# A change to a kernel

A Trainium2 kernel in raw Bass. Each change is traced through the code before it is run; then its result is given, and at the end why.

## The inputs

The reference program's inputs, by name, type and shape:

~~~text
x: float32 [6250, 96]
src: int32 [200000]
dst: int32 [200000]
edge_attr_96: float32 [200000, 96]
L0_gnn_W: float32 [96, 96]
L0_gnn_att_src: float32 [96]
L0_gnn_att_dst: float32 [96]
L0_gnn_bias: float32 [96]
L1_gnn_W_pre: float32 [96, 96]
L1_gnn_b_pre: float32 [96]
L1_gnn_W1: float32 [96, 96]
L1_gnn_b1: float32 [96]
L1_gnn_W2: float32 [96, 96]
L1_gnn_b2: float32 [96]
~~~

## The kernel

This version passes the check below. Parts that the changes do not touch are left out, as marked.

~~~python
from contextlib import ExitStack
import concourse.bass as bass
from concourse import mybir
FP32 = mybir.dt.float32
# ... lines 5 to 10 stand in the diff
P = 128
TILES = 8
SLOTS = 5
RING = 3
WIN = 72
SLIM = 40
SLIM_ROUNDS = 19
FAR = 2.0 ** 50
NEG = -1e30
SLOPE = 0.2
EPS = 1e-5
CB = 4
BOOKED = 5
# ... lines 24 to 29 stand in the diff
    GE = P * TILES
    GROUPS = -(-E // GE)
    ROUNDS = (GROUPS - 1) // SLOTS
    LAST = GROUPS - 1
    LAST_E = E - LAST * GE
    LAST_T = next(t for t in range(1, TILES + 1) if LAST_E % t == 0 and LAST_E // t <= P)
    assert LAST == ROUNDS * SLOTS and LAST_T == TILES // 2
# ... lines 37 to 39 left out
    CHUNKS = -(-N // CN)
    LAST_N = N - (CHUNKS - 1) * CN
    assert LAST_N <= P and CHUNKS % RING == 1
    FULL = N // P
    NP = CHUNKS * CN
    assert NP >= N + WIN
# ... lines 46 to 49 left out
    assert SLIM_G <= TG <= P and 1 < SLIM_ROUNDS < ROUNDS and EVEN < TG - 1
# ... lines 51 to 54 left out
    assert REST_B == CB == 4
    HALF = REST_B // 2
    HALVES = ((0, HALF), (HALF, REST_B))
    LAST_P = (N - FULL * P) // 16 * 16
    assert 0 < LAST_P < N - FULL * P
    STORED = 16 * (MCHUNKS + 5)
    DUE = 16
    assert MCHUNKS < DUE
    MAXW = -(-(N - 1) // SLIM)
    BITS = N.bit_length()
    ctx = ExitStack()
    with ctx:
        def sb(name, shape, dt=FP32):
            return ctx.enter_context(nc.sbuf_tensor(name, shape, dt))
        def sem(name):
            return ctx.enter_context(nc.semaphore(name))
        def sems(name, n):
# ... lines 72 to 77 stand in the diff
        acc = sb("acc", [D1, NP])
        x1 = sb("x1", [P, NP // P, D2])
        src_i = sb("src_i", [P, SLOTS, TILES], INT32)
        src_last = sb("src_last", [P, LAST_T], INT32)
        src_next = sb("src_next", [P, SLOTS, TILES], INT32)
        dst_i = sb("dst_i", [P, SLOTS, TILES], INT32)
        rows = sb("rows", [P, SLOTS, TILES * D2])
        attr = sb("attr", [P, SLOTS, TILES * D])
# ... lines 86 to 97 left out
        no_node = sb("no_node", [P, TILES], INT32)
# ... lines 99 to 126 left out
        rden = sb("rden", [P, 1, CB])
        bst = sb("bst", [P, CB, 6])
        mv = sb("mv", [P, 1, 2 * CB])
        var = sb("var", [P, 2, CB])
# ... lines 131 to 136 stand in the diff
        high = sb("high", [TG, 2])
        steps_i = sb("steps_i", [TG, 2, MAXW], INT32)
        more = sb("more", [TG, 2, MAXW])
        extra = sb("extra", [TG, 2])
# ... lines 141 to 143 left out
        win_tab = sb("win_tab", [1, 3, GROUPS + 1], INT32)
        group_no = sb("group_no", [TG, 2], INT32)
        chunk_end = sb("chunk_end", [TG, MCHUNKS], INT32)
# ... lines 147 to 149 left out
        ready = onehot[0:1, :, :].rearrange("p s n -> p (s n)")[:, 0:ROUNDS * MCHUNKS]\
            .rearrange("p (r c) -> p r c", c=MCHUNKS)
        ready_n = sb("ready_n", [1, ROUNDS + 2])
        due_tab = sb("due_tab", [1, ROUNDS + 1], INT32)
# ... lines 154 to 157 left out
        assert max(b - a for a, b in zip(PIECE, PIECE[1:])) <= PART and ERA % HOTS == 0 and HC >= BOOKED * P
        key_i = sb("key_i", [P, NB], INT32)
# ... lines 160 to 164 left out
        assert at_got + BOOKED * D <= 2 * NP
        h32 = node[:, 0:at_tab].rearrange("p (a d) -> p a d", d=D)
        tab = node[:, at_tab:at_src].bitcast(BF16).rearrange("p (a k d) -> p a k d", k=3, d=D)
        src_all = node[:, at_src:at_src16].bitcast(INT32)
        src16 = node[:, at_src16:at_got].bitcast(INT16).rearrange("p (r e) -> p r e", r=3)
        got = node[:, at_got:at_got + BOOKED * D].rearrange("p (u d) -> p u d", d=D)
        pair = ctx.enter_context(nc.psum_tensor("pair", [P, 2, 512], FP32))
# ... lines 172 to 174 left out
        assert AT_SCORE < CHUNKS - 1
        parts = [(0, 1), (1, 2), (2, 4), (4, 6), (6, 8), (8, CHUNKS - 1)]
        s_x = sems("s_x", len(parts) + 1)
        s_w0 = sem("s_w0")
        s_last = sem("s_last")
        s_w = sem("s_w")
        s_dsts = sem("s_dsts")
        s_const = sem("s_const")
# ... lines 183 to 185 left out
        s_line = sem("s_line")
        s_begun = sem("s_begun")
        s_since = sem("s_since")
        s_tab0 = sem("s_tab0")
# ... lines 190 to 225 left out
        class Edge:
            def __init__(self, n):
                self.src = sems(f"e{n}_src", SLOTS)
                self.dst = sems(f"e{n}_dst", SLOTS)
                self.attr = sems(f"e{n}_attr", SLOTS)
                self.rows = sems(f"e{n}_rows", SLOTS)
# ... lines 232 to 261 left out
        e0, e1 = Edge(0), Edge(1)
        t0, tx = Top("t0"), Top("tx")
        x0_acc, x1_acc = sem("x0_acc"), sem("x1_acc")
        x0_v, x1_v = sem("x0_v"), sem("x1_v")
        e0_far = sem("e0_far")
        e0_part = sem("e0_part")
# ... lines 268 to 273 stand in the diff
        def p_slope(w, n=TILES):
            return pair[:, 0:n // (TILES // 2), 0:TILES // 2 * w].rearrange("p h (j n) -> p h j n", n=w)
        p_node, p_node2 = bank[6], bank[7]
        p_half, p_half2, p_half3 = (bank[6], bank[7]), (bank[5], bank[2]), (bank[0], bank[1])
        p_line = bank[7][0:1, 0:2 * GROUPS]
# ... lines 279 to 282 left out
        p_attr = pair.rearrange("p h n -> p (h n)")[:, 0:TILES * D]
        p_dst1 = pair.rearrange("p h n -> p (h n)")[:, TILES * D:TILES * D + TILES]
        assert SLOTS <= 5 and MN + WIN <= 512
        def place0(u, it):
            return rows_next[:, u, :] if second(it) else rows[:, u, :]
        def rows0(u, it):
            return place0(u, it).rearrange("p (j d) -> p j d", j=TILES)
        def rows1(u):
            return rows[:, u, 0:TILES * D].rearrange("p (j d) -> p j d", j=TILES)
        def tiles_of(g):
            return LAST_T if g is LAST else TILES
# ... lines 294 to 305 left out
        def first(it):
            return isinstance(it, int) and it == 0
        def second(it):
            return isinstance(it, int) and it == 1
        def x_here(eng, c):
            for i, (a, b) in enumerate(parts):
                if a <= c < b:
                    eng.wait_ge(s_x[i], 16)
            if c == CHUNKS - 1:
                eng.wait_ge(s_x[-1], 16)
        def groups(eng, body, after_round=None, alone=0):
            def one(it, w, then):
                for u in range(SLOTS):
                    body(it * SLOTS + u, it, u, (w,) * (SLOTS - u) + (then,) * (u + 1))
                if after_round:
                    after_round(it)
            for it in range(alone):
                one(it, SLIM, SLIM)
            with eng.Fori(alone, SLIM_ROUNDS - 1) as it:
                one(it, SLIM, SLIM)
            one(SLIM_ROUNDS - 1, SLIM, WIN)
            with eng.Fori(SLIM_ROUNDS, ROUNDS - 1) as it:
                one(it, WIN, WIN)
            one(ROUNDS - 1, WIN, WIN)
            return body(LAST, ROUNDS, 0, (WIN,))
        def named(it, u, ws):
            return f"{u}_{ws[0]}_{isinstance(it, int)}_{it is ROUNDS}_{first(it)}_{second(it)}"
        due_regs = {}
        def due_chunks(eng, k):
            return eng.value_load(due_tab[0:1, bass.ds(k, 1)], min_val=0, max_val=(MCHUNKS + 1) * DUE)
        def due(eng, k, body, packed=None):
            if packed is None:
                packed = due_chunks(eng, k)
            with eng.If((packed & (DUE - 1)) > 0):
                if eng not in due_regs:
                    due_regs[eng] = eng.alloc_register("due"), eng.alloc_register("chunk")
                n_reg, chunk_reg = due_regs[eng]
                eng.reg_alu(n_reg, packed, DUE - 1, ALU.bitwise_and)
                eng.reg_alu(chunk_reg, packed, DUE.bit_length() - 1, ALU.logical_shift_right)
                with eng.Fori(0, eng.snap(n_reg, min_val=0, max_val=MCHUNKS)):
                    body(eng.snap(chunk_reg, min_val=0, max_val=MCHUNKS - 1))
                    eng.reg_add(chunk_reg, chunk_reg, 1)
        def rest(eng, body, last, packed=None):
            due(eng, ROUNDS, body, packed)
            last(MCHUNKS)
        def cols(half):
            return slice(half[0] * P, half[1] * P)
        def nodes(c, blocks):
            return bass.ds(c * MN, blocks * P)
        def every_chunk(*stages):
            for t in range(-max(lead for lead, _ in stages), CHUNKS):
                for lead, body in stages:
                    c = t + lead
                    if 0 <= c < CHUNKS:
                        body(c, c % RING, c // RING)
        def gathered(g, it):
# ... lines 362 to 374 stand in the diff
        def fetching(it):
            return it is not ROUNDS and it is not ROUNDS - 1
        MARKED = ((0, 1), (2, 3), (4,), (5, 6), (7,))
        FETCHED = ((0, 1), (2, 3), (4,), (5,), (6, 7))
        def piece(c):
            return slice(PIECE[c], PIECE[c + 1])
        class Steps:
            def __init__(self, eng, s, base, most):
                self.eng, self.s, self.base, self.n, self.most = eng, s, base, 0, most
            def step(self, ins):
                self.n += 1
                assert self.n <= self.most
                ins.then_inc(self.s, 1)
            def wait(self, n=None):
                self.eng.wait_ge(self.s, self.base + (n or self.n))
# ... lines 390 to 392 left out
            def done(self):
                assert self.n == self.most
        block = ctx.enter_context(nc.Block())
        @block.sync
        def _(sp):
            def indices(to, of, u, landed):
                sp.dma_start(to[:, u, :], of[u * GE:(u + 1) * GE].rearrange("(p j) -> p j", j=TILES)).then_inc(landed, 16)
            indices(src_i, src, 0, e0.src[0])
            sp.dma_start(w0x[0:D, 0:D], w0).then_inc(s_w0, 16)
            sp.dma_start(att[:, 0:1], att_src.rearrange("(d a) -> d a", a=1)).then_inc(s_w0, 16)
            sp.dma_start(att[:, 1:2], att_dst.rearrange("(d a) -> d a", a=1)).then_inc(s_w0, 16)
            for i, (a, b) in enumerate(parts[:-1]):
                if i == 3:
                    for u in range(1, SLOTS):
                        indices(src_i, src, u, e0.src[u])
                sp.dma_start(x1[:, a * CB:b * CB, 0:D], x[a * CN:b * CN, :].rearrange("(b p) d -> p b d", p=P))\
                    .then_inc(s_x[i], 16)
            sp.wait_ge(s_fill, 1)
            sp.dma_start(x1[0:LAST_N, (CHUNKS - 1) * CB, 0:D], x[(CHUNKS - 1) * CN:N, :]).then_inc(s_x[-1], 16)
            for u in range(SLOTS):
                indices(dst_i, dst, u, e0.dst[u])
            for u in range(SLOTS):
                sp.wait_ge(e0.src[u], 16)
                sp.dma_start(src_next[:, u, :],
                             src[(SLOTS + u) * GE:(SLOTS + u + 1) * GE].rearrange("(p j) -> p j", j=TILES))\
                    .then_inc(e0.src[u], 16)
# ... lines 419 to 422 left out
            sp.dma_start(b1s[:, :], b1.rearrange("(d a) -> d a", a=1)).then_inc(s_w, 16)
            sp.dma_start(b2s[:, :], b2.rearrange("(d a) -> d a", a=1)).then_inc(s_w, 16)
            sp.dma_start(w0x[D:D1, 0:D], bias0.rearrange("(a d) -> a d", a=1)).then_inc(s_w, 16)
            sp.wait_ge(s_fill, 2)
# ... lines 427 to 432 stand in the diff
                    sp.dma_start(table0[bass.ds(c * CN, CN), :].rearrange("(b p) d -> p b d", p=P),
                                 x1[:, bass.ds(c * CB, CB), :]).then_inc(a_st, 16)
                sp.wait_ge(a_row, CHUNKS)
                sp.dma_start(table0[(CHUNKS - 1) * CN:N, :], x1[0:LAST_N, (CHUNKS - 1) * CB, :]).then_inc(a_st, 16)
            def load_edges(e, attrs):
                def body(g, it, u, ws):
                    n, t = (LAST_E, LAST_T) if g is LAST else (GE, TILES)
                    m = n // t
                    sp.wait_ge(e.free, g + 1)
                    if first(it) and not attrs:
                        return
                    if g is LAST:
                        sp.dma_start(dst_i[:, u, :], no_node[:, :]).then_inc(e.pad, 16)
                        sp.wait_ge(e.pad, 16)
                    elif attrs or not second(it):
                        sp.dma_start(src_i[0:m, u, 0:t], src[bass.ds(g * GE, n)].rearrange("(p j) -> p j", j=t))\
                            .then_inc(e.src[u], 16)
                    sp.dma_start(dst_i[0:m, u, 0:t], dst[bass.ds(g * GE, n)].rearrange("(p j) -> p j", j=t))\
                        .then_inc(e.dst[u], 16)
                    if attrs:
                        sp.dma_start(attr[0:m, u, 0:t * D],
# ... lines 454 to 473 stand in the diff
                    at = ((it + (it is not ROUNDS - 1)) * SLOTS + k) * GE + P * (TILES - 1)
                    sp.dma_start(src_all[:, k * P:(k + 1) * P],
                                 src[bass.ds(at, P)].rearrange("(p e) -> p e", p=1).broadcast_to([P, P]))\
                        .then_inc(g_src, 16)
# ... lines 478 to 480 left out
            def store_end(dram, stored):
                for a, b in ((0, LAST_P), (LAST_P, N - FULL * P)):
                    sp.dma_start(dram[FULL * P + a:FULL * P + b, :], by_block(rowt[:, 0, :])[a:b, REST_B - 1, :])\
                        .then_inc(stored, 16)
            def load_table(c):
# ... lines 486 to 488 left out
                sp.dma_start(h32[:, a:full, :], table1[a * P:full * P, :].rearrange("(a p) d -> p a d", p=P))\
                    .then_inc(landed, 16)
                if full < b:
                    sp.dma_start(h32[0:N - FULL * P, FULL, :], table1[FULL * P:N, :]).then_inc(landed, 16)
# ... lines 493 to 503 stand in the diff
                    sp.wait_ge(m_g, MCHUNKS + 2)
                    store_end(table1, m_st)
                    load_booked_src(it)
                if first(it) and u == SLOTS - 1:
                    sp.wait_ge(h_zero, 1)
                    sp.wait_ge(m_st, STORED)
# ... lines 510 to 518 stand in the diff
            store_end(out, f_st)
        @block.gpsimd
        def _(pool):
            pool.memset(ident[:, :], 0.0).then_inc(s_const, 1)
            pool.wait_ge(s_const, 1)
            pool.affine_select(out=ident[:, :], in_=ident[:, :], compare_op=ALU.not_equal, fill=1.0,
                               base=0, pattern=[[-1, P]], channel_multiplier=1).then_inc(s_const, 1)
            pool.iota(group_no[:, :], pattern=[[SLIM_G, 2]], base=1, channel_multiplier=1)
            pool.iota(chunk_end[:, :], pattern=[[MN, MCHUNKS]], base=MN, channel_multiplier=0)
            pool.iota(steps_i[:, 0, :], pattern=[[SLIM, MAXW]], base=SLIM, channel_multiplier=0)
            pool.iota(steps_i[:, 1, :], pattern=[[WIN, MAXW]], base=WIN, channel_multiplier=0).then_inc(s_const, 1)
            pool.iota(key_i[:, :], pattern=[[P, NB]], base=0, channel_multiplier=1)
            pool.iota(iota[:, 0:CN], pattern=[[1, CN]], base=0, channel_multiplier=0).then_inc(s_const, 1)
            pool.wait_ge(s_const, 4)
# ... lines 533 to 539 stand in the diff
                                                    bass.IndirectOffsetOnAxis(ap=src_last[:, j:j + 1], axis=0))\
                                .then_inc(e.rows[u], 16)
                        return
                    pool.wait_ge(e.src[u], 16 * (it + 1))
                    pool.sem_inc(g_go, 1)
                    if e is e0 and first(it):
                        for j in range(TILES):
                            pool.indirect_dma_start(rows0(u, it)[:, j, 0:D], None, x,
                                                    bass.IndirectOffsetOnAxis(ap=src_i[:, u, j:j + 1], axis=0))\
                                .then_inc(e.rows[u], 16)
# ... lines 550 to 553 left out
                    if e is e0 and second(it):
                        pool.wait_ge(e.rows[u], 16 * TILES)
                        for j in range(TILES):
                            pool.indirect_dma_start(rows_next[:, u, j * width:(j + 1) * width], None, table,
# ... lines 558 to 564 stand in the diff
                return body
            groups(pool, gather(e0, table0, D2), alone=2)
            pool.wait_ge(m_st, STORED)
            groups(pool, gather(e1, table1, D), alone=1)
        @block.scalar
        def _(act):
            for k, n in ((0, TG), (1, TG - 1)):
                for a, b in ((0, EVEN), (EVEN, n)):
                    act.dma_start(dsts[a:b, k, :],
                                  dst[(k * SLIM_G + a) * GE:(k * SLIM_G + b) * GE].rearrange("(p e) -> p e", e=GE))\
                        .then_inc(s_dsts, 16)
            tail = E - LAST * GE
            rep = 64
            assert (GE - tail) % rep == 0 and tail >= rep
            act.dma_start(dsts[TG - 1:TG, 1, 0:tail], dst[LAST * GE:E].rearrange("(p e) -> p e", p=1))\
                .then_inc(s_dsts, 16)
            act.dma_start(dsts[TG - 1:TG, 1, tail:GE].rearrange("p (a b) -> p a b", b=rep),
                          dst[E - rep:E].rearrange("(p a b) -> p a b", p=1, a=1)
                          .broadcast_to([1, (GE - tail) // rep, rep])).then_inc(s_dsts, 16)
            a, b = parts[-1]
            act.dma_start(x1[:, a * CB:b * CB, 0:D], x[a * CN:b * CN, :].rearrange("(b p) d -> p b d", p=P))\
                .then_inc(s_x[len(parts) - 1], 16)
            act.wait_ge(s_const, 4)
            for c in range(1, CHUNKS):
                last = act.activation(iota[:, columns(c)], iota[:, 0:CN], ACT.Copy, bias=float(c * CN))
            last.then_inc(s_const, 1)
            def turned(c, u, r):
                act.wait_ge(a_t, c + 1)
                act.activation(acc[0:D, columns(c)], bank[6][0:D, :], ACT.Copy).then_inc(a_tc, 1)
            def columns0(c, u, r):
                act.wait_ge(a_col, c + 1)
                act.activation(adst[:, columns(c)], bank[u][:, :], ACT.Copy)
# ... lines 597 to 602 stand in the diff
                act.reg_alu(act_lo[u], first, (1 << BITS) - 1, ALU.bitwise_and)
                lo = act.snap(act_lo[u], min_val=0, max_val=N - 1)
                act.wait_ge(e0.dst[u], 16 * (it + 1))
                act.activation(far_dst[:, u, :], dst_i[:, u, :], ACT.Copy, scale=-FAR).then_inc(e0_far, 1)
                act.wait_ge(e0_far, g + 1)
                for j in range(tiles_of(g)):
                    last = act.activation(wide(onehot[:, u, :], w)[:, j, :], iota[:, bass.ds(lo, w)], ACT.Square,
                                          scale=FAR, bias=far_dst[:, u, j:j + 1])
                last.then_inc(t0.away, 1)
            def given(g, it, u, w):
                lo = act.snap(act_lo[u], min_val=0, max_val=N - 1)
                act.wait_ge(t0.shift, g + 1)
                act.activation(p_dst[:, 0:w], adst[:, bass.ds(lo, w)], ACT.Copy)
                if first(it):
                    act.wait_ge(e0_score, g + 1)
                else:
                    act.wait_ge(e0.rows[u], gathered(g, it))
                act.activation(p_src, rows0(u, it)[:, :, D1], ACT.Copy).then_inc(t0.given, 1)
            def weights(g, it, u, ws):
                w = ws[0]
                if g is not LAST and u > 0:
                    away(g + 1, it + (u + 1) // SLOTS, (u + 1) % SLOTS, ws[1])
                act.wait_ge(t0.shift, g + 2)
                act.activation(p_slope(w, tiles_of(g)), by_half(score[:, :], w, tiles_of(g)), ACT.Copy, scale=SLOPE).then_inc(t0.slope, 1)
                act.wait_ge(t0.newp, g + 1)
                act.activation(p_newp[:, 0:w], newp[:, 0:w], ACT.Copy).then_inc(t0.newpb, 1)
                if g is not LAST:
# ... lines 630 to 635 left out
                act.activation(onehot[:, u, 0:tiles_of(g) * w], score[:, 0:tiles_of(g) * w], ACT.Exp).then_inc(t0.w, 1)
                further = act.value_load(win_tab[0:1, 1, bass.ds(g, 1)], min_val=0, max_val=MAXW)
                with act.If(further > 0):
                    before = act.value_load(win_tab[0:1, 2, bass.ds(g, 1)], min_val=0, max_val=GROUPS * MAXW)
# ... lines 640 to 643 left out
                if u == SLOTS - 1 and it is not ROUNDS - 1:
                    away(g + 2, it + 1, 1, ws[2])
            act.wait_ge(s_const, 5)
# ... lines 647 to 649 left out
            def middle(c, blocks=MB):
                table_for(ACT.Tanh, 0)
                act.wait_ge(m_rden, c + 1)
                for b in range(blocks):
                    last = act.activation(rowu[:, 0, b * D:(b + 1) * D], p_node[:, b * D1:b * D1 + D], ACT.Tanh,
                                          scale=rden[:, 0, b:b + 1])
# ... lines 656 to 660 left out
                act.activation(x1[:, bass.ds(c * MB, blocks), 0:D], by_block(xs[:, 0, :])[:, 0:blocks, :], ACT.Copy)
                act.wait_ge(m_x1t, c + 1)
                act.activation(colw[0:D, 0, 0:blocks * P], p_node2[0:D, 0:blocks * P], ACT.Copy).then_inc(m_colw, 1)
                act.wait_ge(m_colw, c + 1)
                act.activation(acc[0:D, nodes(c, blocks)], colw[0:D, 0, 0:blocks * P], ACT.Copy).then_inc(m_acc, 1)
# ... lines 666 to 670 left out
                store(table1, c, m_st)
# ... lines 672 to 677 left out
            def middle_last(c):
                table_for(ACT.Tanh, 0)
                for k, (a, b) in enumerate(HALVES):
                    act.wait_ge(m_rden, c + 1 + k)
                    for i in range(a, b):
                        last = act.activation(rowu[:, 0, i * D:(i + 1) * D],
                                              p_half[k][:, (i - a) * D1:(i - a) * D1 + D], ACT.Tanh,
                                              scale=rden[:, 0, i:i + 1])
# ... lines 686 to 689 left out
                for k, (a, b) in enumerate(HALVES):
                    act.wait_ge(m_x1t, c + 1 + k)
                    act.activation(colw[0:D, 0, cols((a, b))], p_half[k][0:D, 0:HALF * P], ACT.Copy).then_inc(m_colw, 1)
                table_for(ACT.Gelu, 2)
                for k, (a, b) in enumerate(HALVES):
# ... lines 695 to 699 left out
                store_third(table1, m_st)
                act.wait_ge(m_colw, c + 2)
                act.activation(acc[0:D, nodes(c, REST_B)], colw[0:D, 0, 0:REST_B * P], ACT.Copy).then_inc(m_acc, 1)
                act.activation(x1[:, bass.ds(c * MB, REST_B), 0:D], by_block(xs[:, 0, :]), ACT.Copy)
            act.sem_inc(t0.w, 1)
            act.sem_inc(m_st, 16)
            act.sem_inc(f_st, 16)
            act.sem_inc(t0.shift, 1)
# ... lines 708 to 714 left out
            groups(act, weights, middle_due, alone=2)
# ... lines 716 to 730 left out
            def final_last(c):
                table_for(ACT.Gelu, 2)
                for k, (a, b) in enumerate(HALVES):
# ... lines 734 to 736 left out
                for k, (a, b) in enumerate(HALVES):
# ... lines 738 to 746 left out
            def feed(g, it, u):
                act.wait_ge(e1_msg, g + 1)
                act.wait_ge(e1.dst[u], loaded1(it, u))
                act.activation(p_dst1, dst_i[:, u, :], ACT.Copy)
                act.wait_ge(e1.attr[u], loaded1(it, u))
                act.activation(p_attr, attr[:, u, :], ACT.Copy).then_inc(e1_fed, 1)
            def shorten_src(it):
                act.wait_ge(g_src, 16 * BOOKED * (it + 1))
                if not first(it):
                    act.wait_ge(g_hot, it * ERA)
                act.activation(src16[:, :, 0:ROW3], src_all.rearrange("p (r e) -> p r e", r=3), ACT.Copy)\
                    .then_inc(g_src16, 1)
            def ahead(g, it, u, ws):
                if first(it):
                    if u == 0:
                        shorten_src(it)
                    for c in MARKED[u]:
                        act.wait_ge(h_in[min(c, ERA - 2)], 16 if c < ERA - 2 else 48)
                        act.activation(tab[:, piece(c), 0, :], h32[:, piece(c), :], ACT.Copy).then_inc(h_hi, 1)
                        act.wait_ge(h_rest, c + 1)
# ... lines 767 to 772 stand in the diff
                    shorten_src(it + 1)
            act.sem_inc(e1_msg, 1)
            act.sem_inc(g_src16, 1)
            act.wait_ge(h_zero, 1)
            feed(0, 0, 0)
            groups(act, ahead, final_due, alone=1)
# ... lines 779 to 781 left out
        def _(pe):
            pe.wait_ge(s_w0, 16 * 3)
            pe.wait_ge(s_const, 2)
# ... lines 785 to 803 left out
            def lines(c, u, r):
                if c == AT_LINES:
                    pe.wait_ge(s_tab0, 1)
                    for k, n in enumerate(TAB_G):
# ... lines 808 to 811 left out
                    pe.transpose(p_begun, begun[:, :, :].rearrange("p c k -> p (c k)"), ident[0:TG, 0:TG])\
                        .then_inc(s_line, 1)
                if c == AT_WINDOWS + 1:
                    pe.wait_ge(s_begun, 1)
# ... lines 816 to 831 left out
            def attend(g, it, u, ws):
                w = ws[0]
                further = pe.value_load(win_tab[0:1, 1, bass.ds(g, 1)], min_val=0, max_val=MAXW)
                with pe.If(further > 0):
                    before = pe.value_load(win_tab[0:1, 2, bass.ds(g, 1)], min_val=0, max_val=GROUPS * MAXW)
# ... lines 837 to 843 left out
                if g is LAST:
# ... lines 845 to 868 left out
            groups(pe, attend, alone=2)
            def unread(n):
                for _ in range(n):
                    pe.matmul(bank[0][:, 0:P], ident[:, :], ones[:, 0:P], start=True, stop=True)
            def middle_last(c):
                for k, (a, b) in enumerate(HALVES):
# ... lines 875 to 880 left out
                for k, (a, b) in enumerate(HALVES):
# ... lines 882 to 886 left out
                for k, (a, b) in enumerate(HALVES):
# ... lines 888 to 894 left out
            pe.matmul(p_acc1, zeros[:, 0:D], zeros[:, 0:WIN], start=True, stop=True).then_inc(e1.acc, 1)
# ... lines 896 to 900 left out
            def fetch(it, c):
                pe.wait_ge(g_hot, it * ERA + c + 1)
                if first(it):
# ... lines 904 to 906 left out
                for i, a in enumerate(range(PIECE[c], PIECE[c + 1])):
                    for t in range(BOOKED):
# ... lines 909 to 923 left out
            def gather_sum(g, it, u, ws):
                w = ws[0]
                if g is LAST:
                    unread(10)
                elif it is ROUNDS - 1 and u == SLOTS - 1:
                    pe.wait_ge(g_out, (ROUNDS - 1) * 2 + 1)
                    unread(12)
                pe.wait_ge(e1_hot, g + 1)
                pe.wait_ge(e1_msg, g + 2)
                pe.wait_ge(e1.free, g + SLOTS)
                window1(p_acc1, onehot[:, u, :], u, e1.acc, w, tiles_of(g))
                further = pe.value_load(win_tab[0:1, 1, bass.ds(g, 1)], min_val=0, max_val=MAXW)
# ... lines 936 to 947 left out
            pe.wait_ge(e1.free, GROUPS + SLOTS)
# ... lines 949 to 966 left out
        def _(v):
            v.sem_inc(e0.free, SLOTS - 1)
            v.sem_inc(e1.free, SLOTS - 1)
            v.sem_inc(a_peak, RING)
            v.memset(x1[:, N // P:NP // P, 0:D], 0.0).then_inc(s_fill, 1)
# ... lines 972 to 984 left out
            v.wait_ge(s_w0, 16 * 3)
# ... lines 986 to 996 left out
            def rows_made(c, u, r):
                x_here(v, c)
                chunk = x1[:, bass.ds(c * CB, CB), :]
                v.tensor_tensor(by_block(rowu[:, u, :]), chunk[:, :, 0:D],
                                w0src[:, None, :].broadcast_to([P, CB, D]), ALU.mult).then_inc(a_v, 1)
# ... lines 1002 to 1004 left out
            def score_column(u):
                v.wait_ge(e0.rows[u], 16 * TILES)
# ... lines 1007 to 1010 left out
            def spans():
                v.wait_ge(s_dsts, 16 * 6)
                v.wait_ge(s_const, 3)
# ... lines 1014 to 1025 left out
                v.tensor_reduce(extra[:, :], more[:, :, :], AX.X, ALU.add).then_inc(s_tab0, 1)
# ... lines 1027 to 1032 left out
            def windows_made():
                v.wait_ge(s_line, 1)
                v.tensor_reduce(begun_col[:, :], p_begun, AX.X, ALU.max)
                v.tensor_copy(line[:, :, :].rearrange("p a g -> p (a g)"), p_line).then_inc(s_begun, 1)
                v.wait_ge(s_begun, 1)
                v.tensor_copy(win_tab[:, 1, 0:GROUPS], line[:, 1, :])
                v.scalar_tensor_tensor(win_tab[:, 0, 0:GROUPS], line[:, 1, :], float(1 << BITS), line[:, 0, :], ALU.mult, ALU.add)
                v.tensor_tensor_scan(upto[:, :], run[:, :], line[:, 1, :], 0.0, ALU.mult, ALU.add).then_inc(s_v, 1)
                v.wait_ge(s_v, 5)
                v.tensor_tensor(win_tab[:, 2, 0:GROUPS], upto[:, :], line[:, 1, :], ALU.subtract).then_inc(s_tab, 1)
            def due_made():
                v.wait_ge(s_since, 1)
                v.wait_ge(s_const, 5)
# ... lines 1046 to 1053 left out
                v.tensor_reduce(ready_n[:, 1:ROUNDS + 1], ready[:, :, :], AX.X, ALU.add).then_inc(s_v, 1)
                v.wait_ge(s_v, 8)
                v.scalar_tensor_tensor(due_tab[:, :], ready_n[:, 0:ROUNDS + 1], DUE - 1.0, ready_n[:, 1:ROUNDS + 2],
                                       ALU.mult, ALU.add).then_inc(s_tab, 1)
# ... lines 1058 to 1111 left out
            def attend(g, it, u, ws):
# ... lines 1113 to 1136 left out
                st.link(v.tensor_tensor(acc[:, before_here], acc[:, before_here], fade[:, (u - 1) % SLOTS, 0:w], ALU.mult))
# ... lines 1138 to 1144 left out
                with v.If(further > 0):
                    before = v.value_load(win_tab[0:1, 2, bass.ds(g, 1)], min_val=0, max_val=GROUPS * MAXW)
                    v.reg_mov(at_reg, lo)
                    with v.Fori(0, further) as k:
# ... lines 1149 to 1151 left out
                        at = v.snap(at_reg, min_val=0, max_val=N - 1)
                        nx = v.snap(before + k, min_val=0, max_val=GROUPS * MAXW)
                        there = bass.ds(at, w)
                        sx = Steps(v, x0_v, nx * STEPSX, STEPSX)
                        scores(sx, at, it, u, w)
                        largest(tx, w)
                        shift(sx, at, w)
                        top_node(sx, tx, nx + 1, w)
                        v.scalar_tensor_tensor(wide(score, w), wide(score, w), SLOPE, wide(score, w), ALU.mult, ALU.max)
# ... lines 1161 to 1168 left out
                        sx.link(v.tensor_tensor(acc[:, there], acc[:, there], fade_x[:, 0:w], ALU.mult))
                        sx.link(v.tensor_tensor(acc[:, there], acc[:, there], px_acc0[:, 0:w], ALU.add))
                        sx.done()
                if g is not LAST:
                    set_window(lo, after, (u + 1) % SLOTS)
                return lo
            def normed(st, y, blocks, made, rooted, n, to, given):
# ... lines 1176 to 1178 left out
                v.sem_inc(s_mark, 1)
# ... lines 1180 to 1182 left out
                here = slice(0, blocks)
# ... lines 1184 to 1187 left out
                st.link(v.scalar_tensor_tensor(newton[:, here], var[:, 0, here], -0.5, rstd[:, 0, here],
                                               ALU.mult, ALU.mult))
                st.link(v.tensor_tensor(newton[:, here], newton[:, here], rstd[:, 0, here], ALU.mult))
                st.link(v.scalar_tensor_tensor(rstd[:, 0, here], newton[:, here], 1.5, rstd[:, 0, here],
                                               ALU.add, ALU.mult))
                for b in range(blocks):
                    last = v.tensor_scalar(to[:, b, :], y[:, b, :], mv[:, 0, 2 * b:2 * b + 1], rstd[:, 0, b:b + 1],
                                           ALU.subtract, ALU.mult)
# ... lines 1196 to 1212 left out
            def normed_last(st, y, made, rooted, n, to, given):
# ... lines 1214 to 1220 left out
                st.link(v.scalar_tensor_tensor(newton[:, :], var[:, 0, :], -0.5, rstd[:, 0, :], ALU.mult, ALU.mult))
                st.link(v.tensor_tensor(newton[:, :], newton[:, :], rstd[:, 0, :], ALU.mult))
                st.link(v.scalar_tensor_tensor(rstd[:, 0, :], newton[:, :], 1.5, rstd[:, 0, :], ALU.add, ALU.mult))
                for half in HALVES:
                    for b in range(*half):
                        last = v.tensor_scalar(to[:, b, :], y[:, b, :], mv[:, 0, 2 * b:2 * b + 1], rstd[:, 0, b:b + 1],
                                               ALU.subtract, ALU.mult)
                    last.then_inc(given, 1)
            def middle_last(c):
# ... lines 1230 to 1233 left out
                for k, (a, b) in enumerate(HALVES):
# ... lines 1235 to 1239 left out
                for k, (a, b) in enumerate(HALVES):
# ... lines 1241 to 1250 left out
            prev = groups(v, attend, middle_due, alone=2)
            left = due_chunks(v, ROUNDS)
            v.wait_ge(e0.acc, GROUPS + 1)
            v.tensor_tensor(acc[:, bass.ds(prev, WIN)], acc[:, bass.ds(prev, WIN)], fade[:, 0, :], ALU.mult).then_inc(s_v, 1)
# ... lines 1255 to 1259 left out
            v.memset(src_all[:, BOOKED * P:HC], 0).then_inc(h_zero, 1)
            v.wait_ge(m_acc, MCHUNKS + 1)
            v.sem_inc(g_done, 1)
            v.sem_inc(g_out, 1)
            v.sem_inc(f_var, 1)
            v.tensor_copy(key[:, :], key_i[:, :])
            def marks(it, c):
                if c == 0:
                    v.wait_ge(g_src16, it + 2)
                if not first(it) or c >= HOTS:
                    v.wait_ge(g_done, it * ERA + c - HOTS + 2)
                for i, a in enumerate(range(PIECE[c], PIECE[c + 1])):
# ... lines 1272 to 1284 left out
                last.then_inc(g_out, 1)
            def marked(g, it, u, lo, w):
                v.wait_ge(e1_fed, g + 1)
                v.tensor_tensor(wide(onehot[:, u, :], w), over_window(p_dst1, w),
                                over_tiles(iota[:, bass.ds(lo, w)], w), ALU.is_equal).then_inc(e1_hot, 1)
# ... lines 1290 to 1295 stand in the diff
                return v.tensor_tensor(rows[:, u, at], got[:, u, :], p_attr[:, at], ALU.mult)
            def added(g, prev, w):
                v.wait_ge(e1.acc, g + 1)
                here = bass.ds(prev, w)
                v.tensor_tensor(acc[0:D, here], acc[0:D, here], p_acc1[:, 0:w], ALU.add).then_inc(e1.free, 1)
            def message(g, it, u, ws):
                w = ws[0]
                lo, further, prev = window(u, "1_" + named(it, u, ws))
                if booked(it, u) and u == 0:
# ... lines 1305 to 1307 left out
                    taken(it, range(1))
                    multiplied_fetched(it, u).then_inc(e1_msg, 1)
                    taken(it, range(1, BOOKED))
                else:
# ... lines 1312 to 1318 stand in the diff
                    before = v.value_load(win_tab[0:1, 2, bass.ds(g, 1)], min_val=0, max_val=GROUPS * MAXW)
                    v.reg_mov(at_reg, lo)
                    with v.Fori(0, further) as k:
                        v.reg_add(at_reg, at_reg, w)
                        at = v.snap(at_reg, min_val=0, max_val=N - 1)
                        v.tensor_tensor(wide(onehot_x, w), over_window(dst_i[:, u, :], w),
                                        over_tiles(iota[:, bass.ds(at, w)], w), ALU.is_equal).then_inc(x1_hot, 1)
                        v.wait_ge(x1_acc, before + k + 1)
                        v.wait_ge(e1.free, g + SLOTS)
                        v.tensor_tensor(acc[0:D, bass.ds(at, w)], acc[0:D, bass.ds(at, w)], px_acc1[:, 0:w], ALU.add)\
                            .then_inc(x1_v, 1)
                        v.wait_ge(x1_v, before + k + 1)
                if fetching(it):
                    for c in MARKED[u]:
                        if first(it):
# ... lines 1334 to 1336 left out
                if g is not LAST:
                    set_window(lo, after, (u + 1) % SLOTS)
                if u == SLOTS - 1 and it is not ROUNDS - 1:
                    next_reg = v.alloc_register("next_" + named(it, u, ws))
                    v.reg_alu(next_reg, after, (1 << BITS) - 1, ALU.bitwise_and)
                    marked(g + 1, it + 1, 0, v.snap(next_reg, min_val=0, max_val=N - 1), ws[1])
                    multiplied(it + 1, 0, TILES - 1)
# ... lines 1344 to 1356 left out
            def final_due(it):
                v.wait_ge(e1.free, it * SLOTS + 2 * SLOTS - 1)
                due(v, it, final)
            set_window(0, load_window(0), 0)
            prev = groups(v, message, final_due, alone=1)
            left = due_chunks(v, ROUNDS)
            v.wait_ge(e1.acc, GROUPS + 1)
            v.wait_ge(e1.free, GROUPS + SLOTS - 1)
            v.tensor_tensor(acc[0:D, bass.ds(prev, WIN)], acc[0:D, bass.ds(prev, WIN)], p_acc1, ALU.add)\
                .then_inc(e1.free, 1)
            v.wait_ge(e1.free, GROUPS + SLOTS)
            def final_last(c):
                st = Steps(v, f_v, c * 7, 9)
                for k, half in enumerate(HALVES):
# ... lines 1371 to 1374 left out
                for k, (a, b) in enumerate(HALVES):
# ... lines 1376 to 1383 left out
_INS = ['x', 'src', 'dst', 'edge_attr_96', 'L0_gnn_W', 'L0_gnn_att_src', 'L0_gnn_att_dst', 'L0_gnn_bias',
        'L1_gnn_W_pre', 'L1_gnn_b_pre', 'L1_gnn_W1', 'L1_gnn_b1', 'L1_gnn_W2', 'L1_gnn_b2']
def kernel(**inputs):
# ... lines 1387 to 1392 left out
    for name in _INS:
        a = _np.ascontiguousarray(inputs[name])
        arrays[f"in_{name}_dram"] = a
        args.append(nc.dram_tensor(f"in_{name}_dram", a.shape, _mybir.dt.from_np(a.dtype), kind="ExternalInput").ap())
    shape = inputs['x'].shape
    args.append(nc.dram_tensor("out_0_dram", shape, _mybir.dt.float32, kind="ExternalOutput").ap())
# ... lines 1399 to 1401 left out
~~~

## The check

Each version is built for the chip and then run in the instruction-level simulator with its race detector on. The run must end, and the outputs must be finite and agree with the reference within bounds. A version can fail by a data race, a semaphore race, a deadlock, NaN or inf, wrong values, a read of memory that it has not written, or a refusal by the build. The simulator fills memory that was never written with NaN and refuses most reads of bytes that still belong to an earlier tile.

## Change 1, to the kernel above

~~~diff
--- before.py
+++ after.py
@@ -5,6 +5,7 @@
 INT32 = mybir.dt.int32
 INT16 = mybir.dt.int16
 BF16 = mybir.dt.bfloat16
+BYTE = mybir.dt.uint8
 ALU = mybir.AluOpType
 ACT = mybir.ActivationFunctionType
 AX = mybir.AxisListType
@@ -24,6 +25,7 @@
 PART = 7
 ROW3, ROW3_PITCH = 214, 216
 HOTS = 2
+BY_SYNC = 60
 def gnn(nc, x, src, dst, edge_attr, w0, att_src, att_dst, bias0, w_pre, b_pre, w1, b1, w2, b2, out):
     N, D = x.shape
     E = src.shape[0]
@@ -72,6 +74,7 @@
             return [sem(f"{name}{i}") for i in range(n)]
         table0 = nc.dram_tensor("table0", (N, D2), FP32, kind="Internal").ap()
         table1 = nc.dram_tensor("table1", (N, D), FP32, kind="Internal").ap()
+        row_at = nc.dram_tensor("row_at", (ROUNDS, P), INT32, kind="Internal").ap()
         iota = sb("iota", [P, NP], mybir.dt.int16)
         node = sb("node", [P, 2 * NP])
         adst, peak = node[:, 0:NP], node[:, NP:2 * NP]
@@ -131,6 +134,10 @@
         rstd = sb("rstd", [P, 1, CB])
         newton = sb("newton", [P, CB])
         unused = sb("unused", [1, 4])
+        single = sb("single", [P, D])
+        sync_at = sb("sync_at", [1, BY_SYNC], INT32)
+        act_at = sb("act_at", [1, P - BY_SYNC], INT32)
+        made_at = attr[0:ROUNDS, SLOTS - 1, 0:P].bitcast(INT32)
         dsts = attr[0:TG, :, :].rearrange("p s n -> p (s n)")[:, 0:2 * GE].bitcast(INT32)\
             .rearrange("p (k e) -> p k e", k=2)
         low = sb("low", [TG, 2])
@@ -268,6 +275,12 @@
         e0_score = sem("e0_score")
         e1_hot, e1_msg, x1_hot = sem("e1_hot"), sem("e1_msg"), sem("x1_hot")
         e1_fed = sem("e1_fed")
+        e1_sync_row, SYNC_ROW = s_w0, 16 * 3
+        e1_sync_at, SYNC_AT = s_x[0], 16
+        e1_act_row, ACT_ROW = s_dsts, 16 * 6
+        e1_act_at, ACT_AT = s_x[len(parts) - 1], 16
+        e1_single, SINGLE = s_tab0, 1
+        e1_sync_go, e1_act_go = s_line, s_begun
         p_top, p_topb, p_newp = bank[0][0:WIN, 0:P], bank[1][:, 0:WIN], bank[1][:, P:P + WIN]
         p_acc0, px_acc0 = bank[2][0:D1, 0:WIN], bank[2][0:D1, P:P + WIN]
         p_src, p_dst = bank[5][:, 0:TILES], bank[5][:, P:P + WIN]
@@ -362,13 +375,21 @@
             return 16 * (TILES * it + (LAST_T if g is LAST else TILES))
         def booked(it, u):
             return u < BOOKED and it is not ROUNDS and not first(it)
+        def rowed(it, u):
+            return u == SLOTS - 1 and not first(it) and it is not ROUNDS - 1 and it is not ROUNDS
+        assert BOOKED == SLOTS
+        def row_bytes(eng, reg):
+            at = eng.snap(reg, True, min_val=0, max_val=(N - 1) * D * 4)
+            return table1.rearrange("n d -> (n d)").bitcast(BYTE)[bass.ds(at, D * 4)].rearrange("(a b) -> a b", a=1)
+        def row_place(p):
+            return single[p:p + 1, :].bitcast(BYTE)
         def loaded1(it, u):
-            if u >= BOOKED:
-                return 16 * (it + 1)
+            if u == SLOTS - 1:
+                return 48 * it + 16 if it is not ROUNDS - 1 else 48 * it
             return 32 * ROUNDS if it is ROUNDS else 32 * it + 16
         def gathered1(it, u):
-            if u >= BOOKED:
-                return 16 * TILES * (it + 1)
+            if u == SLOTS - 1:
+                return 16 * ((TILES - 2) * it + TILES + (it is ROUNDS - 1))
             if it is ROUNDS:
                 return 16 * ((TILES - 1) * (ROUNDS - 1) + TILES + LAST_T)
             return 16 * ((TILES - 1) * it + TILES)
@@ -427,6 +448,8 @@
             sp.dma_start(acc[D:D1, :].rearrange("o (a b) -> o a b", b=P), ones[0:NP // P, :]).then_inc(s_w, 16)
             sp.dma_start(src_last[0:LAST_E // LAST_T, :], src[LAST * GE:E].rearrange("(p j) -> p j", j=LAST_T))\
                 .then_inc(s_last, 16)
+            sp.dma_start(made_at, src[0:ROUNDS * SLOTS * GE].rearrange("(r e) -> r e", r=ROUNDS)[:, SLOTS * GE - 2 * P:SLOTS * GE - P])\
+                .then_inc(s_last, 16)
             def store_table():
                 with sp.Fori(0, CHUNKS - 1) as c:
                     sp.wait_ge(a_row, c + 1)
@@ -454,20 +477,47 @@
                                      edge_attr[bass.ds(g * GE, n), :].rearrange("(p j) d -> p (j d)", j=t))\
                             .then_inc(e.attr[u], 16)
                 return body
-            def load_booked(g, u):
-                cut = P * (TILES - 1)
+            def load_booked(g, it, u):
+                t = TILES - 1 - rowed(it, u)
+                cut = P * t
                 sp.wait_ge(e1.free, g + 1)
-                sp.dma_start(src_i[:, u, 0:TILES - 1], src[bass.ds(g * GE, cut)].rearrange("(p j) -> p j", j=TILES - 1))\
+                sp.dma_start(src_i[:, u, 0:t], src[bass.ds(g * GE, cut)].rearrange("(p j) -> p j", j=t))\
                     .then_inc(e1.src[u], 16)
-                sp.dma_start(dst_i[:, u, 0:TILES - 1], dst[bass.ds(g * GE, cut)].rearrange("(p j) -> p j", j=TILES - 1))\
+                sp.dma_start(dst_i[:, u, 0:t], dst[bass.ds(g * GE, cut)].rearrange("(p j) -> p j", j=t))\
                     .then_inc(e1.dst[u], 16)
-                sp.dma_start(dst_i[:, u, TILES - 1:TILES], dst[bass.ds(g * GE + cut, P)].rearrange("(p j) -> p j", j=1))\
-                    .then_inc(e1.dst[u], 16)
-                sp.dma_start(attr[:, u, 0:(TILES - 1) * D],
-                             edge_attr[bass.ds(g * GE, cut), :].rearrange("(p j) d -> p (j d)", j=TILES - 1))\
+                for j in range(t, TILES):
+                    sp.dma_start(dst_i[:, u, j:j + 1], dst[bass.ds(g * GE + P * j, P)].rearrange("(p j) -> p j", j=1))\
+                        .then_inc(e1.dst[u], 16)
+                sp.dma_start(attr[:, u, 0:t * D],
+                             edge_attr[bass.ds(g * GE, cut), :].rearrange("(p j) d -> p (j d)", j=t))\
                     .then_inc(e1.attr[u], 16)
-                sp.dma_start(attr[:, u, (TILES - 1) * D:TILES * D], edge_attr[bass.ds(g * GE + cut, P), :])\
-                    .then_inc(e1.attr[u], 16)
+                for j in range(t, TILES):
+                    sp.dma_start(attr[:, u, j * D:(j + 1) * D], edge_attr[bass.ds(g * GE + P * j, P), :])\
+                        .then_inc(e1.attr[u], 16)
+            SHARE = -(-BY_SYNC // SLOTS)
+            PORTION = [(k * SHARE, min((k + 1) * SHARE, BY_SYNC)) for k in range(SLOTS)]
+            def fetch_rows(it, portion):
+                a, b = PORTION[portion]
+                if portion == 0:
+                    sp.wait_ge(e1_sync_at, SYNC_AT + 16 * it)
+                    sp.wait_ge(e1_single, SINGLE + it - 1)
+                    sp.sem_inc(e1_sync_go, 1)
+                regs = [sp.alloc_register(f"row{k}_{it}") for k in range(a, b)]
+                sp.load(regs, sync_at[0:1, a:b])
+                for k, reg in enumerate(regs, a):
+                    sp.dma_start(row_place(k), row_bytes(sp, reg)).then_inc(e1_sync_row, 16)
+            def load_rows(it, u):
+                if first(it) or it is ROUNDS:
+                    return
+                if u < START and not second(it):
+                    fetch_rows(it - 1, SLOTS - START + u)
+                if it is ROUNDS - 1:
+                    return
+                if u == START - 1:
+                    sp.dma_start(sync_at[:, :], row_at[bass.ds(it, 1), 0:BY_SYNC]).then_inc(e1_sync_at, 16)
+                if u >= START:
+                    fetch_rows(it, u - START)
+            START = 3
             def load_booked_src(it):
                 sp.wait_ge(g_src16, it + 1)
                 for k in range(BOOKED):
@@ -493,11 +543,12 @@
             plain = load_edges(e1, True)
             def load1(g, it, u, ws):
                 if booked(it, u):
-                    load_booked(g, u)
+                    load_booked(g, it, u)
                 else:
                     plain(g, it, u, ws)
                 if u == 0 and it is not ROUNDS and not first(it):
                     load_booked_src(it)
+                load_rows(it, u)
                 if first(it) and u == SLOTS - 2:
                     sp.wait_ge(m_g, MCHUNKS + 1)
                     store_half(table1, m_st)
@@ -510,9 +561,10 @@
                     for c in range(ERA):
                         load_table(c)
             store_table()
+            sp.wait_ge(e1_act_at, ACT_AT + 16)
             groups(sp, load_edges(e0, False), alone=2)
             sp.wait_ge(e0.free, GROUPS + SLOTS)
-            groups(sp, load1, alone=1)
+            groups(sp, load1, alone=2)
             sp.wait_ge(f_o, MCHUNKS + 1)
             store_half(out, f_st)
             sp.wait_ge(f_o, MCHUNKS + 2)
@@ -533,7 +585,7 @@
             def gather(e, table, width):
                 def body(g, it, u, ws):
                     if g is LAST:
-                        pool.wait_ge(s_last, 16)
+                        pool.wait_ge(s_last, 16 * 2)
                         pool.wait_ge(e.free, LAST + 1)
                         for j in range(LAST_T):
                             pool.indirect_dma_start(rows[:, u, j * width:(j + 1) * width], None, table,
@@ -558,7 +610,7 @@
                                                     bass.IndirectOffsetOnAxis(ap=src_next[:, u, j:j + 1], axis=0))\
                                 .then_inc(e.rows[u], 16)
                         return
-                    for j in range(TILES - (e is e1 and booked(it, u))):
+                    for j in range(TILES - (e is e1 and booked(it, u) + rowed(it, u))):
                         pool.indirect_dma_start(rows[:, u, j * width:(j + 1) * width], None, table,
                                                 bass.IndirectOffsetOnAxis(ap=src_i[:, u, j:j + 1], axis=0))\
                             .then_inc(e.rows[u], 16)
@@ -597,6 +649,10 @@
                 act.activation(zcol[:, u, :], bank[3 + u][:, :], ACT.Copy, scale=SLOPE).then_inc(a_colc, 1)
             act.sem_inc(a_tc, 1)
             every_chunk((1, turned), (0, columns0))
+            act.wait_ge(s_last, 16 * 2)
+            act.activation(made_at, made_at, ACT.Copy, scale=float(D * 4)).then_inc(s_const, 1)
+            act.wait_ge(s_const, 6)
+            act.dma_start(row_at, made_at).then_inc(e1_act_at, 16)
             act_lo = [act.alloc_register(f"window{u}") for u in range(SLOTS)]
             def away(g, it, u, w):
                 first = act.value_load(win_tab[0:1, 0, bass.ds(g, 1)], min_val=0, max_val=(MAXW + 1) << BITS)
@@ -767,6 +823,26 @@
                         act.activation(tab[:, piece(c), 1, :], h32[:, piece(c), :], ACT.Copy).then_inc(h_mid, 1)
                 if g is not LAST:
                     feed(g + 1, it + (u + 1) // SLOTS, (u + 1) % SLOTS)
+                if rowed(it, SLOTS - 1):
+                    if u == 0:
+                        load_row_numbers(it)
+                    if u < SLOTS - 1:
+                        fetch_rows(it, u)
+            def load_row_numbers(it):
+                if second(it):
+                    act.wait_ge(e1_act_at, ACT_AT + 16)
+                act.dma_start(act_at[:, :], row_at[bass.ds(it, 1), BY_SYNC:P]).then_inc(e1_act_at, 16)
+            def fetch_rows(it, part):
+                a, b = BY_ACT[part], BY_ACT[part + 1]
+                if part == 0:
+                    act.wait_ge(e1_act_at, ACT_AT + 16 * (1 + it))
+                    act.wait_ge(e1_single, SINGLE + it - 1)
+                    act.sem_inc(e1_act_go, 1)
+                regs = [act.alloc_register(f"row{k}_{it}") for k in range(a, b)]
+                act.load(regs, act_at[0:1, a:b])
+                for k, reg in enumerate(regs, a):
+                    act.dma_start(row_place(BY_SYNC + k), row_bytes(act, reg)).then_inc(e1_act_row, 16)
+            BY_ACT = (0, 22, 42, 60, P - BY_SYNC)
             def final_due(it):
                 due(act, it, final)
                 if fetching(it):
@@ -1290,6 +1366,11 @@
             def multiplied(it, u, tiles):
                 v.wait_ge(e1.rows[u], gathered1(it, u))
                 return v.tensor_tensor(rows[:, u, 0:tiles * D], rows[:, u, 0:tiles * D], p_attr[:, 0:tiles * D], ALU.mult)
+            def multiplied_row(it, u):
+                v.wait_ge(e1_sync_row, SYNC_ROW + 16 * BY_SYNC * it)
+                v.wait_ge(e1_act_row, ACT_ROW + 16 * (P - BY_SYNC) * it)
+                at = slice((TILES - 2) * D, (TILES - 1) * D)
+                v.tensor_tensor(rows[:, u, at], single[:, :], p_attr[:, at], ALU.mult).then_inc(e1_single, 1)
             def multiplied_fetched(it, u):
                 v.wait_ge(g_out, it * 2 + (u > 0))
                 at = slice((TILES - 1) * D, TILES * D)
@@ -1312,7 +1393,9 @@
                     marked(g, it, u, lo, w)
                     if booked(it, u):
                         multiplied_fetched(it, u)
-                    multiplied(it, u, tiles_of(g) - booked(it, u)).then_inc(e1_msg, 1)
+                    if rowed(it, u):
+                        multiplied_row(it, u)
+                    multiplied(it, u, tiles_of(g) - booked(it, u) - rowed(it, u)).then_inc(e1_msg, 1)
                     added(g, prev, w)
                 after = None if g is LAST else load_window(g + 1)
                 with v.If(further > 0):
~~~

### Trace

1. Diff in order.
 - `BYTE`, `BY_SYNC = 60`; DRAM `row_at` (ROUNDS x 128).
 - New SBUF `single` [128, D], `sync_at`, `act_at`; `made_at` aliases `attr` slot 4.
 - Old semaphores get second uses: `s_w0`, `s_x[0]`, `s_dsts`, `s_x[5]`, `s_tab0`, `s_line`, `s_begun`.
 - `rowed`, `row_bytes`, `row_place`; new counts in `loaded1`, `gathered1` for slot 4.
 - Sync: `made_at` load on `s_last`; `load_booked` split at t; `fetch_rows`, `load_rows`; a wait on `e1_act_at`; `alone=2`.
 - Pool: `s_last` wait 32; one gather fewer when `rowed`.
 - Scalar: scales `made_at`, stores `row_at`; `load_row_numbers`, `fetch_rows` in `ahead`.
 - Vector: `multiplied_row`, and a smaller `multiplied`.

2. Do the slot 4 counts fit? `dst` DMAs: round 0 gives one (16 = 48*0+16). Round 1 has t=6: one plus j=6,7, so 64 = 48+16. Round ROUNDS-1 is not rowed: 16+48(ROUNDS-2)+32 = 48(ROUNDS-1), the other branch. `attr` has the same three. Gathers: 8, then 6 each, then 7: 8+6(ROUNDS-2)+7 = 6(ROUNDS-1)+9, which is `(TILES - 2) * it + TILES + 1`. All agree. The pool expression subtracts `booked + rowed` only for `e1`, giving 6.

3. Are the right edges fetched? Tile 6 of slot 4 lies at offset 5*GE-256 to 5*GE-128 of a round; `made_at` slices exactly that, and `load_booked` takes `dst` and `attr` at `g*GE + P*6`. Partition p holds edge p of the tile. Index times 384 bytes in fp32 is 3*index*2^7, exact while 3*index is below 2^24. `row_bytes` bounds the register at (N-1)*D*4 with a length of D*4, inside the table.

4. Does `made_at` clash with `dsts` or the later `attr` loads? With D = 96, slot 4 starts at word 4*8*96 = 3072 while `dsts` ends at 2*GE = 2048. The scalar engine reads after `s_last` 32, both DMAs counted, and stores after `s_const` 6: four from pool, one after `iota`, one from the scaling. Sync waits `ACT_AT + 16` = 32 before the e0 groups, and so before any `attr` load. That 32 needs the x part and the `row_at` store in full. Other aliases of `attr`, if any, stand in left-out lines.

5. Can the wait before the e0 groups hang? The scalar engine needs `s_last`, issued by sync before `store_table`, and its chunk loops, which need no e0 load beyond those issued early. It arrives.

6. Who orders `row_at` before the scalar engine reads it? `if second(it)` is false in `groups(act, ahead, final_due, alone=1)`, because round 1 is a loop variable there, so that wait is never emitted. The Trainium skill's DMA page says two DMAs of one queue are not ordered and a completion must be awaited. Sync, however, has waited for the completion and then issues e0 loads; `away` waits `e0.dst[u]` at 16*(it+1), which for round 1 needs a sync DMA issued after its wait. The order holds through sync.

7. Sync rounds by hand. it=1: at u=2 `sync_at` loads (s_x[0] 32); u=3 portion 0 waits 16+16*1 = 32 and `s_tab0` >= 1; u=4 portion 1. it=2: u=0,1,2 run portions 2,3,4 of round 1, then `sync_at` is reloaded after portion 4's register load. u=3 waits 48 and `s_tab0` >= 2. it=ROUNDS-1: portions 2 to 4 of ROUNDS-2, then returns. Portions are 12 rows, 60 in all.

8. Can the split portions deadlock with vector? Portion 4 of round 1 follows the load of g=12, which waits `e1.free` >= 13; from the initial 4 that means nine adds, messages 0 to 8. Message 9 is the one that needs the rows. At u=0 there is also `g_src16 >= it+1`, met by `shorten_src(it-1)` after round it-2, which precedes message (it-1, 4). Portion 0 of it=2 (g=13) wants `multiplied_row` of round 1, whose rows are already issued. No cycle appears.

9. Scalar rows: parts 22, 20, 18, 8 at u=0..3 make 68. At u=0, `feed(g + 1)` has already waited for message g, so `e1_single` is satisfied. Part 3 is issued after `feed` of slot 4, which of the messages needs only that of u=3. `act_at` counter: 16+16+16 = 48 = ACT_AT+16*2 at it=1. The next `act_at` load comes after all register loads of that round.

10. Is `single` protected? The 128 partitions are written 0-59 by sync and 60-127 by scalar. Vector waits 48+960*it and 96+1088*it, the exact totals; round it+1 cannot contribute, since both portion 0 waits need the increment of `multiplied_row(it)`. That increment also covers the write-after-read. The table itself: sync waited `m_st` STORED, and the scalar engine waited `h_in`, whose loads followed that wait.

11. `multiplied_row` operands: `single` in SBUF, `p_attr` in PSUM, one PSUM input, which the Trainium skill's PSUM page permits on vector. `marked` waited `e1_fed` first. Writing rows tile 6 follows `added(g-4)`, which saw the window of g-5 complete. `multiplied` then covers tiles 0 to 5 and signals `e1_msg` behind it.

12. Do the reused semaphores confuse old waits? The old thresholds 48, 96, 16, 1 are met long before the e1 rounds. For `s_x[5]` the extra 16 comes after the scalar's last column, and vector's first wait for that part stands at chunk 8. That vector wait's exact order is partly left out, but later repeats are already satisfied.

13. Build risks: register lists of 12 and 22 per fetch, named by `it`, in several code copies; counts reaching about 1088*ROUNDS. The Trainium skill does not say a limit for either. SBUF grows under 1 KiB.

14. Weighing: the riskiest access is the scalar read of `row_at` with its wait dead, closed by sync's `sp.wait_ge(e1_act_at, ACT_AT + 16)` and the later `e0.dst` waits. The counts close; what remains is builder behaviour over registers. A pass is expected.

Verdict before the run: it passes the check (chance of passing: 73 in 100).

### Result

The version passed the check. It also gave the right result on a Trainium2 chip.

## Why change 1 passed

A near version failed with a semaphore race:

~~~text
SemaphoreRace: Activation (I-6051) increments semaphore 105:s_x5 from 32 to 48 and is not ordered after SP (I-345)'s wait for it >= 32, which can be met by Activation (I-2639) (incremented it to 32) and also by this update: on hardware the wait may pass after either.
~~~

From that version to this one:

~~~diff
--- before.py
+++ after.py
@@ -26,5 +26,5 @@
 ROW3, ROW3_PITCH = 214, 216
 HOTS = 2
-BY_SYNC = 56
+BY_SYNC = 60
 def gnn(nc, x, src, dst, edge_attr, w0, att_src, att_dst, bias0, w_pre, b_pre, w1, b1, w2, b2, out):
     N, D = x.shape
@@ -515,6 +515,4 @@
                     return
                 if u == START - 1:
-                    if second(it):
-                        sp.wait_ge(e1_act_at, ACT_AT + 16)
                     sp.dma_start(sync_at[:, :], row_at[bass.ds(it, 1), 0:BY_SYNC]).then_inc(e1_sync_at, 16)
                 if u >= START:
@@ -564,4 +562,5 @@
                         load_table(c)
             store_table()
+            sp.wait_ge(e1_act_at, ACT_AT + 16)
             groups(sp, load_edges(e0, False), alone=2)
             sp.wait_ge(e0.free, GROUPS + SLOTS)
@@ -835,14 +834,14 @@
                 act.dma_start(act_at[:, :], row_at[bass.ds(it, 1), BY_SYNC:P]).then_inc(e1_act_at, 16)
             def fetch_rows(it, part):
-                share = (P - BY_SYNC) // 4
+                a, b = BY_ACT[part], BY_ACT[part + 1]
                 if part == 0:
                     act.wait_ge(e1_act_at, ACT_AT + 16 * (1 + it))
                     act.wait_ge(e1_single, SINGLE + it - 1)
                     act.sem_inc(e1_act_go, 1)
-                regs = [act.alloc_register(f"row{part}_{k}_{it}") for k in range(share)]
-                act.load(regs, act_at[0:1, part * share:(part + 1) * share])
-                for k, reg in enumerate(regs, part * share):
+                regs = [act.alloc_register(f"row{k}_{it}") for k in range(a, b)]
+                act.load(regs, act_at[0:1, a:b])
+                for k, reg in enumerate(regs, a):
                     act.dma_start(row_place(BY_SYNC + k), row_bytes(act, reg)).then_inc(e1_act_row, 16)
-            assert (P - BY_SYNC) % 4 == 0
+            BY_ACT = (0, 22, 42, 60, P - BY_SYNC)
             def final_due(it):
                 due(act, it, final)
~~~

The place most likely to break is the reused `s_x[5]`, here `e1_act_at`. The x load takes it to 16, the `row_at` store to 32, and the first `act_at` load to 48. Sync must know that the store has finished before it reads `row_at`.

The near version asked this in round 1, at u=2: `if second(it):` then `sp.wait_ge(e1_act_at, ACT_AT + 16)`. The scalar engine issues its `act_at` load at u=0 of that round, after `feed` of slot 1. That `feed` needs only loads which sync issues before u=2. So the increment from 32 to 48 was unordered with the wait for 32, which is what the message states for I-6051 and I-345. I-2639 is likely the `row_at` store.

In this version the wait stands before `groups(sp, load_edges(e0, False), alone=2)`. The scalar engine's `away` for round 1 needs `e0.dst[u]` at 32, and its second 16 comes from a sync load issued after the wait. Every increment to 48 therefore follows the wait.

The rule comes from the message: no later increment may meet a wait unless it is ordered after that wait or after the increments that the wait counts. The Trainium skill's DMA page gives a hardware ground: two DMAs in flight on one semaphore can fill its count together. The near version on a chip: not run.

The trace in hindsight. Step 6 decided it: it saw that the scalar guard `if second(it)` is dead under `alone=1`, and followed the order through sync's wait to `e0.dst[u]`. Step 4's claim that 32 "needs the x part and the `row_at` store in full" depends on that chain; the trace did not ask separately whether the increment to 48 could meet the wait, though its order answers it.

Step 5 rests partly on left-out chunk lines, and step 12 leaves one vector order partly to left-out lines. Step 13's doubt about register lists and count size is settled by the passing run, for these sizes. The chip result supports the register-addressed row loads.

To carry over. When a semaphore is reused for later DMAs, from the same queue too, check that the next increment is ordered after each wait on an intermediate count, or after the increments that the wait counts; a wait placed ahead of work the incrementing engine later depends on can give that order.
